# A change to a kernel

A Trainium2 kernel in raw Bass. Each change is traced through the code before it is run; then its result is given, and at the end why.

## The inputs

The reference program's inputs, by name, type and shape:

~~~text
L0_attn_x: float32 [4, 1024, 512]
L0_attn_qn_g: float32 [512]
L0_attn_qn_b: float32 [512]
L0_attn_kvn_g: float32 [512]
L0_attn_kvn_b: float32 [512]
L0_attn_Wq: float32 [512, 512]
L0_attn_bq: float32 [512]
L0_attn_Wkv: float32 [512, 1024]
L0_attn_bkv: float32 [1024]
L0_attn_Wo: float32 [512, 512]
L0_attn_bo: float32 [512]
L0_attn_ln_g: float32 [32]
L0_attn_ln_b: float32 [32]
L0_ffn_w_gate: float32 [2048, 512]
L0_ffn_w_up: float32 [2048, 512]
L0_ffn_w_down: float32 [512, 2048]
L0_c: float32 [4, 512]
L0_wmod: float32 [512, 3072]
~~~

## The kernel

This version passes the check below. Parts that the changes do not touch are left out, as marked.

~~~python
from contextlib import ExitStack
import numpy as np
import concourse.bass as bass
from concourse import mybir
F32 = mybir.dt.float32
F32R = mybir.dt.float32r
ALU = mybir.AluOpType
ACT = mybir.ActivationFunctionType
AX = mybir.AxisListType
P = 128
B = 4
C = 1024
DM = 512
H = 16
HD = DM // H
HID = 2048
KC = DM // P
TB = C // P
NT = B * TB
EPS = 1e-5
MASKED = -1e30
GROUPS = H // 4
THETA = 30000.0
def at_least(eng, sem, value):
    if isinstance(value, int) and value <= 0:
        return
    eng.wait_ge(sem, value)
def pause(nc, eng, spot, data, sem, value):
    eng.wait_ge(sem, value)
    if eng is nc.vector:
        nc.vector.memset(spot, 0.0)
    elif eng is nc.gpsimd:
        nc.gpsimd.tensor_tensor(spot, data, data, ALU.add)
    else:
        nc.scalar.activation(spot, data, ACT.Copy)
def stagger(eng, periods, length, stages):
    last = max(lag for _, lag in stages)
# ... lines 38 to 54 left out
    last = max(lag for _, lag in stages)
# ... lines 56 to 68 left out
def make_identity(nc, pool, ident, ready):
    pool.memset(ident[:], 0.0).then_inc(ready, 1)
    pool.wait_ge(ready, 1)
    pool.affine_select(out=ident[:], in_=ident[:], compare_op=ALU.not_equal, fill=1.0, base=0,
                       pattern=[[-1, P]], channel_multiplier=1).then_inc(ready, 1)
def qkv_stage(nc, args, scratch):
    with ExitStack() as ctx:
        def sb(name, shape, dt=F32):
            return ctx.enter_context(nc.sbuf_tensor(name, shape, dt))
        def sem(name):
            return ctx.enter_context(nc.semaphore(name))
# ... lines 80 to 119 left out
        psT = ctx.enter_context(nc.psum_tensor("a_psT", [P, 2, DM], F32))
        psQ = ctx.enter_context(nc.psum_tensor("a_psQ", [P, 2, 3 * DM], F32))
# ... lines 122 to 144 left out
        def done(b, t):
            return b * TBn + (t + 1)
        def thrice(b, t, n):
            return b * (3 * TBn) + (3 * t + n)
        def first(b, t, at):
            return isinstance(b, int) and b == 0 and t == at
        def late_place(m):
            return slice((m - 2) % 3 * HD, (m - 2) % 3 * HD + B), (m - 2) // 3
# ... lines 153 to 185 left out
            def store(b, t):
                sp.wait_ge(s["qk_ready"], done(b, t))
                sp.wait_ge(s["v_ready"], done(b, t))
                row = scratch["qkv"][bass.ds(b * TB + t, 1)].rearrange("a p n -> p (a n)")
                sp.dma_start(row[:, 0:2 * DM], t2[:, t % 4]).then_inc(stored[t % 4], 16)
                sp.dma_start(row[:, 2 * DM:], v[:, t % 4]).then_inc(stored[t % 4], 16)
# ... lines 192 to 201 left out
        def _(pool):
# ... lines 203 to 208 left out
            def shift_x(b, t):
                pause(nc, pool, spots[:, 4 + t % 4:5 + t % 4], still[:], s["scaled"], done(b, t))
                if first(b, t, 0):
                    pool.wait_ge(small_act, ACT_SHIFT0)
                m = mod1[:].rearrange("p b a n -> p (b a n)")
                pool.tensor_tensor(h[:, t % 4], h[:, t % 4], m[:, bass.ds(b * (2 * DM), DM)], ALU.add).then_inc(s["h_ready"], 1)
            def rotate(b, t):
                pool.wait_ge(s["turns_ready"], done(b, t))
                pool.tensor_tensor(t1[:, t % 4], t1[:, t % 4], t2[:, t % 4], ALU.add).then_inc(s["rotated"], 1)
            def centre(b, t):
                pool.wait_ge(s["means"], done(b, t))
                pool.tensor_tensor(t2[:, t % 4].rearrange("p (h d) -> p h d", d=HD), t1[:, t % 4].rearrange("p (h d) -> p h d", d=HD),
                                   hmean[:, t % 4].unsqueeze(2).broadcast_to([P, 2 * H, HD]), ALU.add).then_inc(s["centred"], 1)
            def norm_heads(b, t):
                pool.wait_ge(s["fac_ready"], done(b, t))
                r = t2[:, t % 4].rearrange("p (h d) -> p h d", d=HD)
                pool.tensor_tensor(r, r, fac[:, t % 4].unsqueeze(2).broadcast_to([P, 2 * H, HD]), ALU.mult).then_inc(s["qk_ready"], 1)
            stagger(pool, B, TB, [(shift_x, 1), (norm_heads, 8), (rotate, 5), (centre, 6)])
        @block.vector
        def _(dve):
# ... lines 229 to 238 left out
            def scale_first():
                dve.wait_ge(small_mm, MM_MOD0)
                dve.tensor_scalar(mod1[:, 0, 1], psQ[:, 1, DM:2 * DM], 1.0, None, ALU.add).then_inc(small_dve, 1)
            def low_weights(k):
                dve.wait_ge(whi_done, k + 1)
                for n, (lo, hi) in enumerate(((0, DM), (DM, 3 * DM))):
                    last = dve.scalar_tensor_tensor(out=wqkv_lo[:, k, lo:hi], in0=w[:, k, lo:hi], scalar=gains[:, n, k:k + 1],
                                                    in1=wqkv_hi[:, k, lo:hi].bitcast(F32), op0=ALU.mult, op1=ALU.subtract)
                last.then_inc(wlo_done, 1)
            def bias_row():
                dve.wait_ge(small_mm, MM_BIAS)
                dve.wait_ge(brow_in, 32)
                dve.tensor_tensor(brow[0:3 * HD], psQ[0:3 * HD, 0, 0:DM], brow[0:3 * HD], ALU.add).then_inc(small_dve, 1)
            def bias_low():
                dve.wait_ge(small_act, ACT_BIAS_HI)
                dve.tensor_tensor(blo[0:3 * HD], brow[0:3 * HD], bias2[0:3 * HD].bitcast(F32), ALU.subtract).then_inc(small_dve, 1)
            def scale_row():
                dve.wait_ge(small_mm, MM_ROWS)
                dve.tensor_scalar(rows1[HD:HD + B], psQ[HD:HD + B, 1, 2 * DM:], 1.0, None, ALU.add).then_inc(small_dve, 1)
            def stat_x(b, t):
                dve.wait_ge(x_in[t % 4], b * (16 * TB // 4) + 16 * (t // 4 + 1))
                dve.bn_stats(stats[:, t % 4, 0], x[:, t % 4]).then_inc(s["st1"], 1)
                pause(nc, dve, spots[:, 2:3], None, s["st1"], done(b, t))
                dve.bn_aggr(mv[:, t % 4, 0], stats[:, t % 4, 0]).then_inc(s["mv1"], 1)
            def norm_x(b, t):
# ... lines 264 to 274 left out
                dve.scalar_tensor_tensor(out=h[:, t % 4], in0=x[:, t % 4], scalar=mv[:, t % 4, 0, 0:1], in1=m[:, bass.ds(b * (2 * DM) + DM, DM)],
                                         op0=ALU.subtract, op1=ALU.mult).then_inc(s["xh"], 1)
                if first(b, t, 0):
                    low_weights(0)
# ... lines 279 to 283 left out
            def stat_h(b, t):
                dve.wait_ge(s["h_ready"], done(b, t))
                dve.bn_stats(stats[:, t % 4, 1], h[:, t % 4]).then_inc(s["st2"], 1)
                pause(nc, dve, spots[:, 3:4], None, s["st2"], done(b, t))
                dve.bn_aggr(mv[:, t % 4, 1], stats[:, t % 4, 1]).then_inc(s["mv2"], 1)
            def norm_h(b, t):
                dve.wait_ge(s["sd2"], done(b, t))
                dve.reciprocal(rs[:, t % 4, 1:2], sd[:, t % 4, 1:2]).then_inc(s["rs2"], 1)
                at_least(dve, s["turned"], done(b, t - 4))
                dve.wait_ge(s["rs2"], done(b, t))
                dve.tensor_scalar(hn[:, t % 4], h[:, t % 4], mv[:, t % 4, 1, 0:1], rs[:, t % 4, 1:2],
                                  ALU.subtract, ALU.mult).then_inc(s["hn_ready"], 1)
                if first(b, t, 0):
                    low_weights(2)
                    low_weights(3)
            def low(b, t):
                dve.wait_ge(s["hi_ready"], done(b, t))
                dve.tensor_tensor(hT_lo[:, t % 2], psT[:, t % 2], hT_hi[:, t % 2].bitcast(F32), ALU.subtract).then_inc(s["lo_ready"], 1)
            def turn(b, t):
# ... lines 303 to 312 left out
                for e in range(2):
                    last = dve.tensor_tensor(o2[:, :, :, e], qk2[:, :, :, 1 - e],
                                             sn[:, :, e].unsqueeze(1).broadcast_to([P, 2 * H, HD // 2]), ALU.mult)
                last.then_inc(s["turns_ready"], 1)
            def means(b, t):
                dve.wait_ge(s["rotated"], done(b, t))
                r = t1[:, t % 4].rearrange("p (h d) -> p h d", d=HD)
                dve.tensor_reduce(hsum[:, t % 4], r, AX.X, ALU.add).then_inc(s["sums"], 1)
                dve.wait_ge(s["sums"], done(b, t))
                dve.tensor_scalar(hmean[:, t % 4], hsum[:, t % 4], -1.0 / HD, None, ALU.mult).then_inc(s["means"], 1)
            def spread(b, t):
                dve.wait_ge(s["squared"], done(b, t))
                dve.tensor_reduce(vsum[:, t % 4], t1[:, t % 4].rearrange("p (h d) -> p h d", d=HD), AX.X, ALU.add)
                dve.tensor_scalar(ms2h[:, t:t + 1], ms2[:, t:t + 1], 1.0 / HD, None, ALU.mult).then_inc(s["rec_ready"], 1)
                dve.wait_ge(s["rec_ready"], thrice(b, t, 1))
                dve.tensor_scalar(den[:, t % 4], vsum[:, t % 4], ms2h[:, t:t + 1], EPS, ALU.mult, ALU.add).then_inc(s["rec_ready"], 1)
                dve.wait_ge(s["rec_ready"], thrice(b, t, 2))
                dve.reciprocal(rec[:, t % 4], den[:, t % 4]).then_inc(s["rec_ready"], 1)
# ... lines 331 to 333 left out
            dve.tensor_scalar(sign[two], late[two], 0.0, 2.0, ALU.is_ge, ALU.mult)
            dve.tensor_scalar(size[two], late[two], -1.0, None, ALU.mult).then_inc(late_step, 1)
            dve.wait_ge(late_step, 1)
            dve.tensor_tensor(size[two], size[two], late[two], ALU.max).then_inc(late_step, 1)
            dve.wait_ge(late_step, 2)
            dve.tensor_scalar(size[two], size[two], 0.25, None, ALU.max).then_inc(late_step, 1)
            dve.wait_ge(late_step, 3)
            dve.scalar_tensor_tensor(out=late[two], in0=sign[two], scalar=-1.0, in1=size[two], op0=ALU.add, op1=ALU.mult).then_inc(late_step, 1)
        @block.scalar
        def _(act):
# ... lines 344 to 349 left out
            def high_weights(k):
                if k == 0:
                    act.wait_ge(w_in, 32)
                    act.wait_ge(gain_in, 32)
                for n, (lo, hi) in enumerate(((0, DM), (DM, 3 * DM))):
                    last = act.activation(wqkv_hi[:, k, lo:hi], w[:, k, lo:hi], ACT.Copy, scale=gains[:, n, k:k + 1])
                last.then_inc(whi_done, 1)
            def shift_first():
                act.wait_ge(small_mm, MM_MOD0)
                act.activation(mod1[:, 0, 0], psQ[:, 1, 0:DM], ACT.Copy).then_inc(small_act, 1)
            def high_bias():
                act.wait_ge(small_dve, DVE_BROW)
                act.wait_ge(cleared, 3)
                act.activation(bias2[0:3 * HD], brow[0:3 * HD], ACT.Copy).then_inc(small_act, 1)
            def shift_row():
                act.wait_ge(small_mm, MM_ROWS)
                act.activation(rows1[0:B], psQ[0:B, 1, 2 * DM:], ACT.Copy).then_inc(small_act, 1)
            def root_x(b, t):
                act.wait_ge(s["mv1"], done(b, t))
                act.activation(sd[:, t % 4, 0:1], mv[:, t % 4, 0, 1:2], ACT.Sqrt, bias=eps[:, 0:1]).then_inc(s["sd1"], 1)
                if first(b, t, 0):
                    high_weights(0)
                    shift_first()
                    high_weights(1)
                if first(b, t, 1):
                    high_weights(2)
                    high_bias()
                    shift_row()
                    high_weights(3)
            def scale_x(b, t):
                act.wait_ge(s["xh"], done(b, t))
                act.activation(h[:, t % 4], h[:, t % 4], ACT.Copy, scale=rs[:, t % 4, 0:1]).then_inc(s["scaled"], 1)
            def square_h(b, t):
                act.wait_ge(s["h_ready"], done(b, t))
                at_least(act, s["ssq"], done(b, t - 1))
                act.activation(junk[:], h[:, t % 4], ACT.Square, scale=float(HD) ** -0.25,
                               accum_out=ms2[:, t:t + 1]).then_inc(s["ssq"], 1)
            def root_h(b, t):
                act.wait_ge(s["mv2"], done(b, t))
                act.activation(sd[:, t % 4, 1:2], mv[:, t % 4, 1, 1:2], ACT.Sqrt, bias=eps[:, 0:1]).then_inc(s["sd2"], 1)
            def high(b, t):
                act.wait_ge(s["turned"], done(b, t))
                at_least(act, s["qkv_mm"], done(b, t - 2))
                act.activation(hT_hi[:, t % 2], psT[:, t % 2], ACT.Copy).then_inc(s["hi_ready"], 1)
            def take_v(b, t):
                act.wait_ge(s["qkv_mm"], done(b, t))
                at_least(act, stored[t % 4], b * (32 * TB // 4) + 32 * (t // 4))
                act.activation(v[:, t % 4], psQ[:, t % 2, 2 * DM:], ACT.Copy).then_inc(s["v_ready"], 1)
            def square_heads(b, t):
                act.wait_ge(s["centred"], done(b, t))
                act.activation(t1[:, t % 4], t2[:, t % 4], ACT.Square).then_inc(s["squared"], 1)
            def factor(b, t):
                act.wait_ge(s["rec_ready"], thrice(b, t, 3))
                act.activation(fac[:, t % 4], rec[:, t % 4], ACT.Sqrt, scale=ms2[:, t:t + 1]).then_inc(s["fac_ready"], 1)
            stagger(act, B, TB, [(scale_x, 1), (high, 3), (root_h, 2), (root_x, 0), (take_v, 5), (square_h, 2), (square_heads, 6), (factor, 7)])
            act.wait_ge(small_mm, MM_LATE)
# ... lines 406 to 412 left out
        def _(pe):
            pe.wait_ge(silu_done, 1)
            pe.wait_ge(wmod_in[0], 16)
            for m in (1, 0):
                for k in range(KC):
                    mm = pe.matmul(psQ[:, 1, m * DM:(m + 1) * DM], c_wide[:, k], wmod[:, k, m * DM:(m + 1) * DM],
                                   start=(k == 0), stop=(k == KC - 1))
            mm.then_inc(small_mm, 1)
            pe.wait_ge(w_in, 32)
            pe.wait_ge(widened, 1)
            for k in range(KC):
                for m in range(3):
                    mm = pe.matmul(psQ[m * HD:(m + 1) * HD, 0, 0:DM], shifts_wide[:, min(m, 1), k], w[:, k, m * DM:(m + 1) * DM],
                                   start=(k == 0), stop=(k == KC - 1), skip_group_check=True)
            mm.then_inc(small_mm, 1)
            pe.wait_ge(silu_done, 2)
            for k in range(KC):
                for m in range(2):
                    mm = pe.matmul(psQ[m * HD:m * HD + B, 1, 2 * DM:], c_silu[:, k], wmod[:, k, m * DM:(m + 1) * DM],
                                   start=(k == 0), stop=(k == KC - 1), skip_group_check=True)
            mm.then_inc(small_mm, 1)
            pe.wait_ge(s["ident_ready"], 2)
            def turn_h(b, t):
                pe.wait_ge(s["hn_ready"], done(b, t))
                at_least(pe, s["lo_ready"], done(b, t - 2))
                for k in range(KC):
                    last = pe.transpose(psT[:, t % 2, k * P:(k + 1) * P], hn[:, t % 4, k * P:(k + 1) * P], ident[:])
                last.then_inc(s["turned"], 1)
            def product(b, t):
                pe.wait_ge(s["lo_ready"], done(b, t))
# ... lines 443 to 451 left out
                for m in range(3):
# ... lines 453 to 464 left out
                    last = pe.matmul(out, chosen[:, m], bias2[:], start=False, stop=True)
                last.then_inc(s["qkv_mm"], 1)
            stagger(pe, B, TB, [(turn_h, 3), (product, 4)])
            pe.wait_ge(wmod_in[1], 16)
            pe.wait_ge(s["turns_ready"], NT - 1)
            pe.wait_ge(s["v_ready"], NT - 1)
            for k in range(KC):
                for m in range(2, 6):
                    at, n = late_place(m)
                    mm = pe.matmul(psQ[at, 0, n * DM:(n + 1) * DM], c_silu[:, k], wmod[:, k, m * DM:(m + 1) * DM],
                                   start=(k == 0), stop=(k == KC - 1), skip_group_check=True)
            mm.then_inc(small_mm, 1)
def attention_stage(nc, args, scratch):
    NG = B * GROUPS
    HALF = TB // 2
    W = HALF * P
    ROWS = 3 * HD
    NR = ROWS + 2
    ITEMS = [(p, t, n) for p in range(2) for t in range(TB) for n in range(t // HALF + 1)]
    BLOCKS = [(half, kb) for half in range(2) for kb in range((half + 1) * HALF)]
    NI, NW = len(ITEMS), len(BLOCKS)
    assert NI == 2 * NW
    SHIFT_LAG = NW + 2
    BUFS = 3
    def unit(k):
        return k // NW, k % NW
    def score_at(k):
        n, w = unit(k)
        return (n, w) if 0 <= n < NG else None
    def prep_at(k):
        n, w = unit(k)
        return (n + 1, (1, 3).index(w)) if -1 <= n < NG - 1 and w in (1, 3) else None
    def peaks_at(k):
        n, w = unit(k)
        return n - 1 if 1 <= n <= NG and w == 0 else None
    def shift_at(k):
        n, w = unit(k - SHIFT_LAG)
        return (n, w) if 0 <= n < NG else None
    def weigh_at(k):
        return shift_at(k - 1)
    def take_at(k):
        at = shift_at(k - 2)
        return (at[0], BLOCKS[at[1]][0]) if at and BLOCKS[at[1]][1] == (BLOCKS[at[1]][0] + 1) * HALF - 1 else None
    STEPS = range(-NW, NG * NW + SHIFT_LAG + NW + 6)
    turns = []
    for k in STEPS:
        if score_at(k):
            turns += [("score", NI * score_at(k)[0] + 2 * score_at(k)[1] + i) for i in range(2)]
        if prep_at(k):
            turns.append(("prep", 2 * prep_at(k)[0] + prep_at(k)[1]))
        if peaks_at(k) is not None:
            turns.append(("peaks", peaks_at(k)))
    order = {what: i for i, what in enumerate(turns)}
    with ExitStack() as ctx:
        def sb(name, shape, dt=F32):
            return ctx.enter_context(nc.sbuf_tensor(name, shape, dt))
        def sem(name):
            return ctx.enter_context(nc.semaphore(name))
        ident = sb("b_ident", [P, P])
        ident_r = sb("b_ident_r", [P, P], F32R)
        mask = sb("b_mask", [P, P])
        mask_r = sb("b_mask_r", [P, P], F32R)
        ones = sb("b_ones", [P, HD])
        land = sb("b_land", [P, 2, TB, P])
        v = sb("b_v", [P, 2, TB, P])
        whole = sb("b_whole", [P, C])
        halves = sb("b_halves", [P, 4, C], F32R)
        ln = sb("b_ln", [P, 2])
        ln_q = sb("b_ln_q", [P, 2])
        stack = sb("b_stack", [P, BUFS, 2, 4, C], F32R)
        top = sb("b_top", [P, 2, 2, 4 * TB])
        least = sb("b_least", [P, 4 * TB])
        peaks = sb("b_peaks", [P, P])
        peak_rows = sb("b_peak_rows", [8 * TB, P])
        probT = sb("b_probT", [P, 3, 4, W])
        sums = sb("b_sums", [P, 2, C])
        few = sb("b_few", [P, 2, C // HD])
        att = sb("b_att", [P, 2, C])
        psA = ctx.enter_context(nc.psum_tensor("b_psA", [P, 2, 2, W], F32))
        psB = ctx.enter_context(nc.psum_tensor("b_psB", [P, 2, W], F32))
        psO = ctx.enter_context(nc.psum_tensor("b_psO", [P, W], F32))
        psL = ctx.enter_context(nc.psum_tensor("b_psL", [P, W], F32))
        names = ("mask_in ln_ready whole ident_ready consts k_ones qk_in v_in turned hi_done lo_done scored maxed peaks_ready "
                 "peaks_turned peaks_copied peaks_in shifted expd weighed summed taken_o taken_l sums_out few_in inverted few_out "
                 "wide_in scaled end_inverted end_scaled").split()
        s = {n: sem("b_" + n) for n in names}
        stack_in = [sem(f"b_stack_in{j}") for j in range(4)]
        stored = sem("b_stored")
        block = ctx.enter_context(nc.Block())
        def slot(what, i):
            return psA[:, order[(what, i)] % 2]
        def slot_free(pe, what, i):
            at = order[(what, i)] - 2
            if at >= 0:
                before, n = turns[at]
                pe.wait_ge(s[{"score": "maxed", "prep": "whole", "peaks": "peaks_copied"}[before]], n + 1)
        @block.sync
        def _(sp):
            def rows_of(n):
                src = scratch["qkv"].ap().rearrange("(b t) p n -> b p t n", t=TB)
                return src[n // GROUPS]
            def load(n):
                at_least(sp, s["turned"], 2 * n)
                at = n % GROUPS * P
                for m in (1, 0):
                    sp.dma_start(land[:, m], rows_of(n)[:, :, at + m * DM:at + m * DM + P]).then_inc(s["qk_in"], 16)
            def load_v(n):
                at_least(sp, s["weighed"], NW * (n - 1))
                at = n % GROUPS * P + 2 * DM
                sp.dma_start(v[:, n % 2], rows_of(n)[:, :, at:at + P]).then_inc(s["v_in"], 16)
            def lay_stacks(n):
                at_least(sp, s["shifted"], 4 * NW * (n - BUFS + 1))
                sp.wait_ge(s["lo_done"], 2 * n + 2)
                for j in range(4):
                    for r, pair in enumerate((slice(0, 4, 3), slice(2, 4), slice(0, 2))):
                        sp.dma_start(stack[r * HD:(r + 1) * HD, n % BUFS, :, j].bitcast(F32),
                                     halves[j * HD:(j + 1) * HD, pair].bitcast(F32)).then_inc(stack_in[j], 16)
            def lay_peaks(n):
                sp.wait_ge(s["peaks_copied"], n + 1)
                for hl in range(2):
                    dst = stack[ROWS + hl:ROWS + hl + 1, n % BUFS, 1].rearrange("a j (t p) -> a (j t) p", p=P)
                    sp.dma_start(dst.bitcast(F32), peak_rows[hl * 4 * TB:(hl + 1) * 4 * TB, :]).then_inc(s["peaks_in"], 16)
            def store(n):
                if n < NG - 1:
                    sp.wait_ge(s["scaled"], n + 1)
                else:
                    sp.wait_ge(s["end_scaled"], 1)
                dst = scratch["att"][n // GROUPS * TB:(n // GROUPS + 1) * TB, :, n % GROUPS, :].rearrange("t p q -> p t q")
                sp.dma_start(dst, att[:, n % 2].rearrange("p (t q) -> p t q", q=P)).then_inc(stored, 16)
            load(0)
            for j in range(4):
                for n, name in enumerate(("ln_g", "ln_b")):
                    sp.dma_start(ln[j * HD:(j + 1) * HD, n:n + 1], args[name].rearrange("(d a) -> d a", a=1)).then_inc(s["mask_in"], 16)
            sp.dma_start(mask[:], args["mask"]).then_inc(s["mask_in"], 16)
            for k in STEPS:
                n, w = unit(k)
# ... lines 601 to 612 left out
        def _(pool):
# ... lines 614 to 619 left out
            def high(n, m):
                pool.wait_ge(s["whole"], 2 * n + m + 1)
                if m == 0:
                    for j in range(4):
                        at_least(pool, stack_in[j], 48 * n)
                pool.tensor_scalar(halves[:, 3 if m else 0], whole[:], 1.0, 1.0, ALU.mult, ALU.mult).then_inc(s["hi_done"], 1)
            def normalise(n):
                pool.wait_ge(s["taken_l"], 2 * n + 2)
# ... lines 628 to 633 left out
                for j in range(4):
                    pool.dma_start(sums[j * HD:(j + 1) * HD, n % 2], scratch["sums"][1, j:j + 1].broadcast_to([HD, C])).then_inc(s["wide_in"], 16)
                pool.wait_ge(s["wide_in"], 64 * n + 64)
                pool.wait_ge(s["taken_o"], 2 * n + 2)
                pool.tensor_tensor(att[:, n % 2], att[:, n % 2], sums[:, n % 2], ALU.mult).then_inc(s["scaled"], 1)
            for k in STEPS:
                if prep_at(k):
                    high(*prep_at(k))
                at = take_at(k)
                if at and at[1] == 1 and at[0] < NG - 1:
                    normalise(at[0])
        @block.tensor
        def _(pe):
            pe.wait_ge(s["ident_ready"], 2)
            def prepare(n, m):
                if m == 0:
                    pe.wait_ge(s["qk_in"], 32 * n + 32)
                slot_free(pe, "prep", 2 * n + m)
                out = slot("prep", 2 * n + m).rearrange("p a w -> p (a w)")
                for t in range(TB):
                    mm = pe.transpose(out[:, t * P:(t + 1) * P], land[:, 1 - m, t], ident[:])
                mm.then_inc(s["turned"], 1)
            def score(n, i):
                p, t, m = ITEMS[i]
                if n == 0 and i == 0:
                    pe.wait_ge(s["consts"], 4)
                if t == 0:
                    for j in (2 * p, 2 * p + 1):
                        pe.wait_ge(stack_in[j], 48 * n + 48)
                slot_free(pe, "score", NI * n + i)
                out = slot("score", NI * n + i)
                lo, hi = m * W, min((m + 1) * W, (t + 1) * P)
                for h in range(2):
                    j = 2 * p + h
                    mm = pe.matmul(out[:, h, 0:hi - lo], stack[0:ROWS, n % BUFS, 1, j, t * P:(t + 1) * P],
                                   stack[0:ROWS, n % BUFS, 0, j, lo:hi], start=True, stop=True)
                    if hi == (t + 1) * P:
                        mm = pe.matmul(out[:, h, hi - lo - P:hi - lo], ident_r[:], mask_r[:], start=False, stop=True,
                                       skip_group_check=True)
                mm.then_inc(s["scored"], 1)
            def turn_peaks(n):
                pe.wait_ge(s["peaks_ready"], 3 * n + 3)
                slot_free(pe, "peaks", n)
                pe.transpose(slot("peaks", n)[:, 0, 0:P], peaks[:], ident[:]).then_inc(s["peaks_turned"], 1)
            def shift(n, w, j):
                half, kb = BLOCKS[w]
                i = 4 * (NW * n + w) + j
                if w == 0 and j == 0:
                    pe.wait_ge(s["peaks_in"], 32 * n + 32)
                    pe.wait_ge(s["k_ones"], 1 + BUFS)
                at_least(pe, s["expd"], i - 1)
                first = max(kb, half * HALF)
                cols = slice(0, (half + 1) * W - first * P)
                mm = pe.matmul(psB[:, i % 2, cols], stack[0:NR, n % BUFS, 0, j, kb * P:(kb + 1) * P],
                               stack[0:NR, n % BUFS, 1, j, first * P:(half + 1) * W], start=True, stop=True)
                if first == kb:
                    mm = pe.matmul(psB[:, i % 2, 0:P], mask_r[:], ident_r[:], start=False, stop=True, skip_group_check=True)
                mm.then_inc(s["shifted"], 1)
            def weigh(n, w, summing):
                half, kb = BLOCKS[w]
                if not summing:
                    pe.wait_ge(s["expd"], 4 * (NW * n + w) + 4)
                    if w == 0:
                        pe.wait_ge(s["v_in"], 16 * n + 16)
                if kb == 0:
                    at_least(pe, s["taken_l" if summing else "taken_o"], 2 * n + half)
                first = max(kb, half * HALF)
                out = psL if summing else psO
                for j in range(4):
                    rows = slice(j * HD, (j + 1) * HD)
                    mm = pe.matmul(out[rows, (first - half * HALF) * P:W], ones[:] if summing else v[:, n % 2, kb, rows],
                                   probT[:, (NW * n + w) % 3, j, 0:(half + 1) * W - first * P],
                                   start=(kb == 0), stop=(kb == (half + 1) * HALF - 1), skip_group_check=True)
                mm.then_inc(s["summed" if summing else "weighed"], 1)
            for k in STEPS:
                for i in range(2):
                    if shift_at(k):
                        shift(*shift_at(k), 2 * i)
                        shift(*shift_at(k), 2 * i + 1)
                    if i == 0 and score_at(k):
                        n, w = score_at(k)
                        score(n, 2 * w)
                        score(n, 2 * w + 1)
                if prep_at(k):
                    prepare(*prep_at(k))
                if peaks_at(k) is not None:
                    turn_peaks(peaks_at(k))
                if weigh_at(k):
                    weigh(*weigh_at(k), False)
                    weigh(*weigh_at(k), True)
        @block.vector
        def _(dve):
            dve.wait_ge(s["mask_in"], 16 * 9)
            dve.tensor_copy(mask_r[:], mask[:]).then_inc(s["consts"], 1)
            dve.wait_ge(s["ident_ready"], 2)
            dve.tensor_copy(ident_r[:], ident[:]).then_inc(s["consts"], 1)
            dve.memset(top[:], 3.0e38).then_inc(s["consts"], 1)
            dve.memset(peaks[:], 0.0).then_inc(s["consts"], 1)
            dve.tensor_scalar(ln_q[:], ln[:], float(HD) ** -0.5, None, ALU.mult).then_inc(s["ln_ready"], 1)
            dve.wait_ge(s["consts"], 4)
            def low(n, m):
                dve.wait_ge(s["hi_done"], 2 * n + m + 1)
                hi, lo = (halves[:, 3], halves[:, 1]) if m else (halves[:, 0], halves[:, 2])
                dve.tensor_tensor(lo, whole[:], hi.bitcast(F32), ALU.subtract).then_inc(s["lo_done"], 1)
            def peak(n, i):
                p, t, m = ITEMS[i]
                dve.wait_ge(s["scored"], NI * n + i + 1)
                width = min(W, (t + 1) * P - m * W)
                out = top[:, n % 2, m].rearrange("p (j t) -> p j t", t=TB)[:, 2 * p:2 * p + 2, t]
                dve.tensor_reduce(out, slot("score", NI * n + i)[:, :, 0:width], AX.X, ALU.max, negate=True).then_inc(s["maxed"], 1)
            def gather(n):
                dve.wait_ge(s["maxed"], NI * (n + 1))
                at_least(dve, s["peaks_turned"], n)
                dve.tensor_tensor(least[:], top[:, n % 2, 0], top[:, n % 2, 1], ALU.min).then_inc(s["peaks_ready"], 1)
                dve.wait_ge(s["peaks_ready"], 3 * n + 1)
                hi = peaks[:, 0:4 * TB]
                dve.tensor_copy(hi.bitcast(F32R), least[:]).then_inc(s["peaks_ready"], 1)
                dve.wait_ge(s["peaks_ready"], 3 * n + 2)
                dve.tensor_tensor(peaks[:, 4 * TB:8 * TB].bitcast(F32R), least[:], hi, ALU.subtract).then_inc(s["peaks_ready"], 1)
            def take(n, half):
                dve.wait_ge(s["weighed"], NW * n + (HALF if half == 0 else NW))
                at_least(dve, s["scaled"], n - 1)
                at_least(dve, stored, 16 * (n - 1))
                dve.tensor_copy(att[:, n % 2, half * W:(half + 1) * W], psO[:]).then_inc(s["taken_o"], 1)
            def finish(half):
                n = NG - 1
                cols = slice(half * W, (half + 1) * W)
                dve.wait_ge(s["taken_l"], 2 * n + half + 1)
                dve.reciprocal(sums[:, n % 2, cols], sums[:, n % 2, cols]).then_inc(s["end_inverted"], 1)
                dve.wait_ge(s["taken_o"], 2 * n + half + 1)
                dve.wait_ge(s["end_inverted"], half + 1)
                mul = dve.tensor_tensor(att[:, n % 2, cols], att[:, n % 2, cols], sums[:, n % 2, cols], ALU.mult)
                if half == 1:
                    mul.then_inc(s["end_scaled"], 1)
            for k in STEPS:
                if take_at(k):
                    take(*take_at(k))
                for i in range(2):
                    if score_at(k):
                        n, w = score_at(k)
                        peak(n, 2 * w + i)
                if score_at(k) and score_at(k)[1] == NW - 1:
                    gather(score_at(k)[0])
                if prep_at(k):
                    low(*prep_at(k))
                at = take_at(k - 5)
                if at and at[1] == 1 and at[0] < NG - 1:
                    dve.wait_ge(s["few_in"], 16 * at[0] + 16)
                    dve.reciprocal(few[:, 1], few[:, 0]).then_inc(s["inverted"], 1)
                at = take_at(k)
                if at and at[0] == NG - 1:
                    finish(at[1])
        @block.scalar
        def _(act):
            act.wait_ge(s["ln_ready"], 1)
            def widen(n, m):
                c = ln_q if m else ln
                at_least(act, s["lo_done"], 2 * n + m)
                act.wait_ge(s["turned"], 2 * n + m + 1)
                act.activation(whole[:], slot("prep", 2 * n + m).rearrange("p a w -> p (a w)"), ACT.Identity,
                               scale=c[:, 0:1], bias=c[:, 1:2]).then_inc(s["whole"], 1)
            def exponent(n, w, j):
                half, kb = BLOCKS[w]
                i = 4 * (NW * n + w) + j
                act.wait_ge(s["shifted"], i + 1)
                if j == 0:
                    at_least(act, s["summed"], NW * n + w - 2)
                    at_least(act, s["weighed"], NW * n + w - 2)
                width = (half + 1) * W - max(kb, half * HALF) * P
                act.activation(probT[:, (NW * n + w) % 3, j, 0:width], psB[:, i % 2, 0:width], ACT.Exp).then_inc(s["expd"], 1)
            def copy_peaks(n):
                act.wait_ge(s["peaks_turned"], n + 1)
                at_least(act, s["peaks_in"], 32 * n)
                act.activation(peak_rows[:], slot("peaks", n)[0:8 * TB, 0, 0:P], ACT.Copy).then_inc(s["peaks_copied"], 1)
            def take(n, half):
                act.wait_ge(s["summed"], NW * n + (HALF if half == 0 else NW))
                at_least(act, s["scaled"], n - 1)
                act.activation(sums[:, n % 2, half * W:(half + 1) * W], psL[:], ACT.Copy).then_inc(s["taken_l"], 1)
# ... lines 812 to 821 left out
def project_stage(nc, args, scratch, w_hi, w_lo):
    PIECE = HID // 4
    with ExitStack() as ctx:
        def sb(name, shape, dt=F32):
            return ctx.enter_context(nc.sbuf_tensor(name, shape, dt))
        def sem(name):
            return ctx.enter_context(nc.semaphore(name))
# ... lines 829 to 851 left out
        psP = ctx.enter_context(nc.psum_tensor("p_psP", [P, 2, DM], F32))
        psT = ctx.enter_context(nc.psum_tensor("p_psT", [P, 2, DM], F32))
# ... lines 854 to 862 left out
        def done(b, t):
            return b * TB + (t + 1)
        def uses(b, t):
            return b * (16 * TB // 4) + 16 * (t // 4 + 1)
# ... lines 867 to 872 left out
            def load(b, t):
                at_least(sp, s["at_lo"], done(b, t - 4))
                at_least(sp, s["x1"], done(b, t - 4))
                src = scratch["att"][bass.ds(b * TB + t, 1)].rearrange("a p k q -> p (a k) q")
                sp.dma_start(at[:, t % 4], src).then_inc(at_in[t % 4], 16)
                sp.dma_start(x[:, t % 4], args["x"][bass.ds(b * TB + t, 1)].rearrange("a p n -> p (a n)")).then_inc(x_in[t % 4], 16)
            def store(b, t):
                sp.wait_ge(s["x1"], done(b, t))
                sp.dma_start(scratch["x1"][bass.ds(b * TB + t, 1)].rearrange("a p n -> p (a n)"), x1[:, t % 4]).then_inc(x1_out[t % 4], 16)
            def store_h2(b, t):
                sp.wait_ge(s["h2_ready"], done(b, t))
                dst = scratch["h2"][bass.ds(b * TB + t, 1)].rearrange("a p k q -> p (a k) q")
                sp.dma_start(dst, h2[:, t % 4]).then_inc(h2_out[t % 4], 16)
# ... lines 886 to 890 left out
        def _(pool):
# ... lines 892 to 898 left out
            PIECES = [(k, m, h) for k in range(KC) for m in range(2) for h in range(4)]
            def load_piece(n):
                k, m, h = PIECES[n]
                at_least(pool, s["piece_lo"], n - 1)
                src = args["wu_t" if m else "wg_t"][k * P:(k + 1) * P, h * PIECE:(h + 1) * PIECE]
                pool.dma_start(wland[:, n % 2], src).then_inc(piece_in[n % 2], 16)
            load_piece(0)
            for n, (k, m, h) in enumerate(PIECES):
# ... lines 907 to 909 left out
                pool.wait_ge(piece_in[n % 2], 16 * (n // 2 + 1))
                pool.tensor_scalar(w_hi[:, m, k, cols], wland[:, n % 2], 1.0, 1.0, ALU.mult, ALU.mult).then_inc(s["piece_hi"], 1)
                pool.wait_ge(s["piece_hi"], n + 1)
                pool.tensor_tensor(w_lo[:, m, k, cols], wland[:, n % 2], w_hi[:, m, k, cols].bitcast(F32), ALU.subtract).then_inc(s["piece_lo"], 1)
        @block.scalar
        def _(act):
# ... lines 916 to 918 left out
            def high(b, t):
                act.wait_ge(at_in[t % 4], uses(b, t))
                at_least(act, s["projected"], done(b, t - 2))
                act.activation(at_hi[:, t % 2], at[:, t % 4], ACT.Copy).then_inc(s["at_hi"], 1)
            def root(b, t):
                act.wait_ge(s["mv"], done(b, t))
                act.activation(sd[:, t % 4:t % 4 + 1], mv[:, t % 4, 1:2], ACT.Sqrt, bias=eps[:, 0:1]).then_inc(s["sd"], 1)
            def modulate(b, t):
                at_least(act, h2_out[t % 4], uses(b, t - 4))
                pause(nc, act, spots[:, t % 2:t % 2 + 1], psT[0:1, t % 2, 0:1], s["turned"], done(b, t))
                for k in range(KC):
                    m = [mod2[:, n].rearrange("p b k -> p (b k)")[:, bass.ds(b * KC + k, 1)] for n in range(2)]
                    last = act.activation(h2[:, t % 4, k], psT[:, t % 2, k * P:(k + 1) * P], ACT.Identity, bias=m[0], scale=m[1])
                last.then_inc(s["h2_ready"], 1)
            act.wait_ge(s["mod_in"], 16 * 2 * B)
            stagger(act, B, TB, [(root, 3), (high, 0), (modulate, 4)])
        @block.vector
        def _(dve):
# ... lines 937 to 949 left out
            def low(b, t):
                dve.wait_ge(s["at_hi"], done(b, t))
                dve.tensor_tensor(at_lo[:, t % 2], at[:, t % 4], at_hi[:, t % 2].bitcast(F32), ALU.subtract).then_inc(s["at_lo"], 1)
            def residual(b, t):
                dve.wait_ge(s["projected"], done(b, t))
                g = gate[:].rearrange("p b n -> p (b n)")[:, bass.ds(b * DM, DM)]
                dve.tensor_tensor(gated[:, t % 2], psP[:, t % 2], g, ALU.mult).then_inc(s["gated"], 1)
                dve.wait_ge(x_in[t % 4], uses(b, t))
                at_least(dve, x1_out[t % 4], uses(b, t - 4))
                dve.wait_ge(s["gated"], done(b, t))
                dve.tensor_tensor(x1[:, t % 4], gated[:, t % 2], x[:, t % 4], ALU.add).then_inc(s["x1"], 1)
                dve.wait_ge(s["x1"], done(b, t))
                dve.bn_stats(stats[:, t % 4], x1[:, t % 4]).then_inc(s["st"], 1)
                pause(nc, dve, spots[:, 2:3], None, s["st"], done(b, t))
                dve.bn_aggr(mv[:, t % 4], stats[:, t % 4]).then_inc(s["mv"], 1)
            def norm(b, t):
                dve.wait_ge(s["sd"], done(b, t))
                dve.reciprocal(rs[:, t % 4:t % 4 + 1], sd[:, t % 4:t % 4 + 1]).then_inc(s["rs"], 1)
                at_least(dve, s["turned"], done(b, t - 2))
                dve.wait_ge(s["rs"], done(b, t))
                dve.tensor_scalar(xh[:, t % 2], x1[:, t % 4], mv[:, t % 4, 0:1], rs[:, t % 4:t % 4 + 1],
                                  ALU.subtract, ALU.mult).then_inc(s["xh"], 1)
            dve.wait_ge(s["gate_in"], 16 * B)
            stagger(dve, B, TB, [(norm, 3), (residual, 2), (low, 0)])
        @block.tensor
        def _(pe):
# ... lines 976 to 979 left out
            def project(b, t):
                pe.wait_ge(s["at_lo"], done(b, t))
                at_least(pe, s["gated"], done(b, t - 2))
                out = psP[:, t % 2]
                pe.matmul(out, ones_r[:], bias2[:], start=True, stop=False)
                for k in range(KC):
                    pe.matmul(out, at_hi[:, t % 2, k], wo_hi[:, k], start=False, stop=False)
                    pe.matmul(out, at_hi[:, t % 2, k], wo_lo[:, k], start=False, stop=False)
                    last = pe.matmul(out, at_lo[:, t % 2, k], wo_hi[:, k], start=False, stop=(k == KC - 1))
                last.then_inc(s["projected"], 1)
            def turn(b, t):
                pe.wait_ge(s["xh"], done(b, t))
                at_least(pe, s["h2_ready"], done(b, t - 2))
                for k in range(KC):
                    last = pe.transpose(psT[:, t % 2, k * P:(k + 1) * P], xh[:, t % 2, k * P:(k + 1) * P], ident[:])
                last.then_inc(s["turned"], 1)
            stagger(pe, B, TB, [(project, 1), (turn, 3)])
def ffn_stage(nc, args, scratch, w_hi, w_lo, out):
    NB = NT // 4
    T = 4 * P
    HC = HID // P
    NU = NB * HC
    with ExitStack() as ctx:
        def sb(name, shape, dt=F32):
            return ctx.enter_context(nc.sbuf_tensor(name, shape, dt))
        def sem(name):
            return ctx.enter_context(nc.semaphore(name))
# ... lines 1007 to 1018 left out
        psG = ctx.enter_context(nc.psum_tensor("f_psG", [P, 2, T], F32))
        psU = ctx.enter_context(nc.psum_tensor("f_psU", [P, 2, T], F32))
        psD = ctx.enter_context(nc.psum_tensor("f_psD", [P, 4, DM], F32))
# ... lines 1022 to 1031 left out
        def _(sp):
            def load_h(i):
                at_least(sp, s["h_lo"], KC * i)
                at_least(sp, out_done, 64 * (i - 1))
                sp.dma_start(land[:], scratch["h2"][i * 4:(i + 1) * 4].rearrange("t p k q -> p t k q")).then_inc(s["h_in"], 16)
            def load_wd(u):
                at_least(sp, s["wd_lo"], u - 1)
                c = u % HC
                sp.dma_start(wd[:, u % 2], args["wd_t"][c * P:(c + 1) * P, :]).then_inc(wd_in[u % 2], 16)
            def load_x1(i):
                sp.wait_ge(s["h_lo"], KC * min(i + 2, NB))
                at_least(sp, out_done, 64 * i)
                src = scratch["x1"].ap().rearrange("(i t) p n -> i p t n", t=4)
                sp.dma_start(land[:].rearrange("p t k q -> p t (k q)"), src[i]).then_inc(x1_in, 16)
                if i % 2 == 0:
                    at_least(sp, s["scaled"], 4 * i)
                    src = scratch["mod"][i // 2:i // 2 + 1, 5, :]
                    sp.dma_start(gate[:], src.broadcast_to([P, DM])).then_inc(gate_in, 16)
            def store(i):
                for t in range(4):
                    sp.wait_ge(s["final"], 4 * i + t + 1)
                    sp.dma_start(out[i * 4 + t:i * 4 + t + 1].rearrange("a p n -> p (a n)"), x1[:, t]).then_inc(out_done, 16)
# ... lines 1054 to 1066 left out
        def _(pool):
            for u in range(NU):
                at_least(pool, s["down"], u - 1)
                pool.wait_ge(wd_in[u % 2], 16 * (u // 2 + 1))
                pool.tensor_scalar(wd_hi[:, u % 2], wd[:, u % 2], 1.0, 1.0, ALU.mult, ALU.mult).then_inc(s["wd_hi"], 1)
                pool.wait_ge(s["wd_hi"], u + 1)
                pool.tensor_tensor(wd_lo[:, u % 2], wd[:, u % 2], wd_hi[:, u % 2].bitcast(F32), ALU.subtract).then_inc(s["wd_lo"], 1)
        @block.scalar
        def _(act):
            def split_h(i, k):
                if k == 0:
                    act.wait_ge(s["h_in"], 16 * i + 16)
                    at_least(act, s["up_mm"], HC * (i - 1))
                act.activation(hT_hi[:, i % 2, k].rearrange("p (t q) -> p t q", q=P), land[:, :, k], ACT.Copy).then_inc(s["h_hi"], 1)
            def high(u):
                act.wait_ge(s["gu"], u + 1)
                at_least(act, s["down"], u - 1)
                act.activation(gu_hi[:, u % 2], gu[:, u % 2], ACT.Copy).then_inc(s["gu_hi"], 1)
            def gated(u):
                act.wait_ge(s["gate_mm"], u + 1)
                at_least(act, s["gu"], u - 1)
                act.activation(silu[:, u % 2], psG[:, u % 2], ACT.Silu).then_inc(s["silu"], 1)
# ... lines 1089 to 1100 left out
            def split_h(i, k):
                dve.wait_ge(s["h_hi"], KC * i + k + 1)
                whole, hi, lo = land[:, :, k], *[x[:, i % 2, k].rearrange("p (t q) -> p t q", q=P) for x in (hT_hi, hT_lo)]
                dve.tensor_tensor(lo, whole, hi.bitcast(F32), ALU.subtract).then_inc(s["h_lo"], 1)
            def product(u):
                dve.wait_ge(s["up_mm"], u + 1)
                dve.wait_ge(s["silu"], u + 1)
                at_least(dve, s["gu_hi"], u - 1)
                dve.tensor_tensor(gu[:, u % 2], psU[:, u % 2], silu[:, u % 2], ALU.mult).then_inc(s["gu"], 1)
            def low(u):
                dve.wait_ge(s["gu_hi"], u + 1)
                dve.tensor_tensor(gu_lo[:, u % 2], gu[:, u % 2], gu_hi[:, u % 2].bitcast(F32), ALU.subtract).then_inc(s["gu_lo"], 1)
            def scale(i, t):
                if t == 0:
                    dve.wait_ge(gate_in, 16 * (i // 2 + 1))
                    at_least(dve, s["final"], 4 * i)
                if t < 3:
                    dve.wait_ge(s["down_t"], 3 * i + t + 1)
                else:
                    dve.wait_ge(s["down"], HC * (i + 1))
                dve.tensor_tensor(scaled[:, t], psD[:, t], gate[:], ALU.mult).then_inc(s["scaled"], 1)
            def add(i, t):
                dve.wait_ge(x1_in, 16 * i + 16)
                dve.wait_ge(s["scaled"], 4 * i + t + 1)
                dve.tensor_tensor(x1[:, t], x1[:, t], scaled[:, t], ALU.add).then_inc(s["final"], 1)
# ... lines 1126 to 1159 left out
            def matrix(u, m):
                i, c = u // HC, u % HC
                out_c = (psG, psU)[m][:, u % 2]
                cols = slice(c * P, (c + 1) * P)
                for k in range(KC):
                    if c == 0 and m == 0:
                        pe.wait_ge(s["h_lo"], KC * i + k + 1)
                    hi, lo = hT_hi[:, i % 2, k], hT_lo[:, i % 2, k]
                    pe.matmul(out_c, w_hi[:, m, k, cols], hi, start=(k == 0), stop=False)
                    pe.matmul(out_c, w_lo[:, m, k, cols], hi, start=False, stop=False)
                    mm = pe.matmul(out_c, w_hi[:, m, k, cols], lo, start=False, stop=(k == KC - 1))
                mm.then_inc(s["up_mm" if m else "gate_mm"], 1)
# ... lines 1172 to 1179 left out
def layer(nc, args, out):
    scratch = {
        "mod": nc.dram_tensor("mod_d", [B, 6, DM], F32),
        "qkv": nc.dram_tensor("qkv_d", [NT, P, 3 * DM], F32),
        "sums": nc.dram_tensor("sums_d", [2, 4, C], F32),
        "att": nc.dram_tensor("att_d", [NT, P, KC, P], F32),
        "x1": nc.dram_tensor("x1_d", [NT, P, DM], F32),
        "h2": nc.dram_tensor("h2_d", [NT, P, KC, P], F32),
    }
    with ExitStack() as ctx:
        qkv_stage(nc, args, scratch)
        attention_stage(nc, args, scratch)
        w_hi = ctx.enter_context(nc.sbuf_tensor("w_hi", [P, 2, KC, HID], F32R))
        w_lo = ctx.enter_context(nc.sbuf_tensor("w_lo", [P, 2, KC, HID], F32R))
        project_stage(nc, args, scratch, w_hi, w_lo)
        ffn_stage(nc, args, scratch, w_hi, w_lo, out)
def rotary_tables():
    freqs = (np.arange(0, HD, 2, dtype=np.float32) / np.float32(HD)) * np.log(np.float32(THETA))
    ang = np.arange(C, dtype=np.float32)[:, None] * freqs[None, :].astype(np.float32)
    cos, sin = np.cos(ang), np.sin(ang)
    return (np.stack([cos, cos], -1).reshape(C, HD).astype(np.float32),
            np.stack([-sin, sin], -1).reshape(C, HD).astype(np.float32))
def columns(v):
    return np.moveaxis(v.reshape(KC, P, *v.shape[1:]), 0, 1)
def kernel(**inputs):
# ... lines 1205 to 1218 left out
    for name, value in data.items():
        arrays["in_" + name] = np.ascontiguousarray(value)
        args[name] = nc.dram_tensor("in_" + name, value.shape, F32, kind="ExternalInput").ap()
    out = nc.dram_tensor("out", [NT, P, DM], F32, kind="ExternalOutput").ap()
# ... lines 1223 to 1226 left out
~~~

## The check

Each version is built for the chip and then run in the instruction-level simulator with its race detector on. The run must end, and the outputs must be finite and agree with the reference within bounds. A version can fail by a data race, a semaphore race, a deadlock, NaN or inf, wrong values, a read of memory that it has not written, or a refusal by the build. The simulator fills memory that was never written with NaN and refuses most reads of bytes that still belong to an earlier tile.

## Change 1, to the kernel above

~~~diff
--- before.py
+++ after.py
@@ -533,6 +533,8 @@
         ln_q = sb("b_ln_q", [P, 2])
         stack = sb("b_stack", [P, BUFS, 2, 4, C], F32R)
         top = sb("b_top", [P, 2, 2, 4 * TB])
+        corner = sb("b_corner", [P, 2, 4 * TB])
+        masked = sb("b_masked", [P, 4, P])
         least = sb("b_least", [P, 4 * TB])
         peaks = sb("b_peaks", [P, P])
         peak_rows = sb("b_peak_rows", [8 * TB, P])
@@ -667,12 +669,9 @@
                     j = 2 * p + h
                     mm = pe.matmul(out[:, h, 0:hi - lo], stack[0:ROWS, n % BUFS, 1, j, t * P:(t + 1) * P],
                                    stack[0:ROWS, n % BUFS, 0, j, lo:hi], start=True, stop=True)
-                    if hi == (t + 1) * P:
-                        mm = pe.matmul(out[:, h, hi - lo - P:hi - lo], ident_r[:], mask_r[:], start=False, stop=True,
-                                       skip_group_check=True)
                 mm.then_inc(s["scored"], 1)
             def turn_peaks(n):
-                pe.wait_ge(s["peaks_ready"], 3 * n + 3)
+                pe.wait_ge(s["peaks_ready"], 4 * n + 4)
                 slot_free(pe, "peaks", n)
                 pe.transpose(slot("peaks", n)[:, 0, 0:P], peaks[:], ident[:]).then_inc(s["peaks_turned"], 1)
             def shift(n, w, j):
@@ -739,16 +738,28 @@
                 p, t, m = ITEMS[i]
                 dve.wait_ge(s["scored"], NI * n + i + 1)
                 width = min(W, (t + 1) * P - m * W)
-                out = top[:, n % 2, m].rearrange("p (j t) -> p j t", t=TB)[:, 2 * p:2 * p + 2, t]
-                dve.tensor_reduce(out, slot("score", NI * n + i)[:, :, 0:width], AX.X, ALU.max, negate=True).then_inc(s["maxed"], 1)
+                into = top[:, n % 2, m].rearrange("p (j t) -> p j t", t=TB)[:, 2 * p:2 * p + 2, t]
+                tile = slot("score", NI * n + i)
+                if width == (t + 1) * P - m * W:
+                    width -= P
+                    at_least(dve, s["maxed"], NI * n + i - 1)
+                    for h in range(2):
+                        j = (2 * p + h) * TB + t
+                        last = dve.tensor_tensor_reduce(out=masked[:, 2 * (i % 2) + h], in0=tile[:, h, width:width + P], in1=mask[:], scale=1.0, scalar=-3.0e38,
+                                                        op0=ALU.add, op1=ALU.max, accum_out=corner[:, n % 2, j:j + 1])
+                if width:
+                    last = dve.tensor_reduce(into, tile[:, :, 0:width], AX.X, ALU.max, negate=True)
+                last.then_inc(s["maxed"], 1)
             def gather(n):
                 dve.wait_ge(s["maxed"], NI * (n + 1))
                 at_least(dve, s["peaks_turned"], n)
                 dve.tensor_tensor(least[:], top[:, n % 2, 0], top[:, n % 2, 1], ALU.min).then_inc(s["peaks_ready"], 1)
-                dve.wait_ge(s["peaks_ready"], 3 * n + 1)
+                dve.wait_ge(s["peaks_ready"], 4 * n + 1)
+                dve.scalar_tensor_tensor(out=least[:], in0=corner[:, n % 2], scalar=-1.0, in1=least[:], op0=ALU.mult, op1=ALU.min).then_inc(s["peaks_ready"], 1)
+                dve.wait_ge(s["peaks_ready"], 4 * n + 2)
                 hi = peaks[:, 0:4 * TB]
                 dve.tensor_copy(hi.bitcast(F32R), least[:]).then_inc(s["peaks_ready"], 1)
-                dve.wait_ge(s["peaks_ready"], 3 * n + 2)
+                dve.wait_ge(s["peaks_ready"], 4 * n + 3)
                 dve.tensor_tensor(peaks[:, 4 * TB:8 * TB].bitcast(F32R), least[:], hi, ALU.subtract).then_inc(s["peaks_ready"], 1)
             def take(n, half):
                 dve.wait_ge(s["weighed"], NW * n + (HALF if half == 0 else NW))
~~~

### Trace

1. The hunks in order.
 - Hunk 1 adds SBUF `corner` [P,2,4*TB], 256 bytes per partition, and `masked` [P,4,P], 2048 bytes.
 - Hunk 2 removes the `ident_r`/`mask_r` matmul from `score`, which writes psA. `turn_peaks` now waits for `peaks_ready` at `4 * n + 4`.
 - Hunk 3 rewrites `peak`: diagonal items run two `tensor_tensor_reduce` over the last 128 columns into `masked` and `corner`, then a `tensor_reduce` over the remaining width, if any. `gather` gains a `scalar_tensor_tensor` and a fourth `peaks_ready` increment.

2. Space. The printed attention buffers: four 512-byte squares and `ones` give 2176. `land` and `v` make 18560, `whole` 22656, `halves` 39040, `ln`/`ln_q` 39056, and `stack` (3·2·4·1024·4 = 98304) 137360. `top`, `least`, `peaks` and `peak_rows` bring 139024, `probT` 163600, `sums` 171792, `few` 172048, `att` 180240. The additions bring 182544 bytes, against about 212992 usable. `w_hi` and `w_lo` are allocated after this stage returns, so they are not part of the sum. It fits, with room for padding.

3. Item table. W = 512, TB = 8, so per p there are 4 + 8 = 12 items and NI = 24. The old mask condition was `hi == (t + 1) * P`, with hi = min((m+1)·512, (t+1)·128). The new one is `width == (t + 1) * P - m * W`, with width = min(512, (t+1)·128 − 512m).
 - t=0, m=0: 128 = 128, diagonal, width becomes 0.
 - t=3, m=0: 512 = 512, diagonal, 384 remain.
 - t=4, m=0: 512 against 640, not diagonal. t=4, m=1: 128 = 128, diagonal, 0 remain.
 - t=7, m=1: 512 = 512, diagonal, 384 remain.
 The old and new conditions select the same items, and the slice `width:width + P` is the old `hi - lo - P:hi - lo`.

4. Is the mask the right way round? The removed matmul took `ident_r` as stationary and `mask_r` as moving operand. The Trainium skill's TensorE page gives `lhsT.T @ rhs`, so it added `mask_r` itself. The new `in1=mask[:]` adds the same matrix. The transposed use in `shift` remains, with `mask_r` stationary, and its mask does not depend on the removed matmul.

5. Is PSUM accumulation still well formed? Each h writes its own 512-column bank of the slot with `start=True, stop=True`. The second h supplies `mm` for `.then_inc(s["scored"], 1)`. No wait was removed with the matmul; `pe.wait_ge(s["consts"], 4)` stays and still precedes the first `shift` use of `mask_r`.

6. Is everything written before it is read? When t=0 or (t=4, m=1), nothing writes `top`. Those places keep `dve.memset(top[:], 3.0e38)`, which covers both n%2 halves and is awaited by `dve.wait_ge(s["consts"], 4)`. No other item writes those places. `corner` gets column j = (2p+h)·8 + t. Each t has exactly one diagonal item per p, and h runs over 2, so all 32 columns are filled before `gather` waits for `maxed` at 24(n+1). `mask` is loaded under `dve.wait_ge(s["mask_in"], 16 * 9)`: eight ln loads plus one mask load make 144.

7. Is `last` always bound? A non-diagonal item has width 512, so the reduce binds it. A diagonal item binds it in the h loop, and the reduce replaces it when width remains. Every item therefore increments `maxed` once.

8. Does that increment cover the unmarked `tensor_tensor_reduce` instructions before it? The skill's TensorE page calls VectorE's queue strict FIFO, and its VectorE page describes each op draining before the next starts. That page also warns that drain does not make a dependent read safe. Here, however, the trailing reduce reads neither `masked` nor `corner`; the consumer waits on the later instruction's completion. `spread` has the same form in use: an unmarked reduce to `vsum`, then a wait on the following `tensor_scalar`. PSUM reuse also follows from `maxed`: PE awaits n+1 through `slot_free`, after the last of three reads of the slot.

9. Reuse of `masked`. Item i uses entries 2·(i%2)+h. `at_least(dve, s["maxed"], NI * n + i - 1)` means items through global index 24n+i−2 are complete.
 - n=0: i=0 and i=1 skip the wait, and their entries have had no earlier writer; i=2 needs maxed ≥ 1, so item 0 is complete.
 - n=5, i=0: 119 required, so index 118 is done, the same parity since NI is even.
 - Last group n=15, i=23: 382 required, index 381 done, same parity.
 Item i−1 uses the other two entries. The wait is on increments from earlier instructions of the same engine, issued in item order, so it cannot block for ever.

10. Reuse of `corner`. Group n+2 rewrites the half that group n read. The read in `gather(n)` increments `peaks_ready` to 4n+2, and DVE waits for that before the copy to `hi`, hence before group n+2. That closes it.

11. `gather` counts. For n=0: the min gives 1, the wait for 1 precedes the in-place `scalar_tensor_tensor`, which gives 2; the wait for 2 precedes the copy, giving 3; the wait for 3 precedes the subtraction, giving 4. PE waits for 4. For n=15 the values are 61 to 64 and PE waits for 64. The next `gather` overwrites `least` after `peaks_turned` reaches n+1, which follows all four increments. The in-place operand has identical input and output patterns.

12. Values. `top` holds negated maxima, so `least` is the smallest negated maximum. `corner` holds the plain maximum; times −1 and then min gives the same convention. At t=0, min(3e38, −corner) selects the finite corner. A row's corner includes its unmasked diagonal; masked entries stay near −1e30 and are finite, above the seed −3.0e38. With `scale=1.0` the sum is unchanged. A negated stale value does not enter.

13. Operand legality. Each `tensor_tensor_reduce` has one PSUM input and one SBUF input, both [P,128] fp32, and the skill's PSUM page limits VectorE to one PSUM tensor input. Output and accumulator are SBUF, and the accumulator is one [P,1] column. The new `scalar_tensor_tensor` has two full-partition SBUF inputs in the same start quadrant. The Trainium skill does not describe `tensor_tensor_reduce` itself, so its exact seed and scale semantics remain a residual risk.

14. Weighing. No certain fault appeared. The riskiest access is the unmarked accumulator write to `corner`, closed for its reader by `dve.wait_ge(s["maxed"], NI * (n + 1))`; the reuse of `masked` is closed by the added `at_least`. The forecast is a pass, with the main doubt on the builder's and simulator's treatment of the new instruction.

Verdict before the run: it passes the check (chance of passing: 77 in 100).

### Result

The version passed the check. It also gave the right result on a Trainium2 chip.

## Why change 1 passed

A near version failed with a data race:

~~~text
RaceCondition: Single-core race (core 0)
WRITE(b_masked) without proper synchronization with prior op WRITE(b_masked) which is DVE instruction #672, but this WRITE is only synchronized with DVE instructions through #671.
Prior Instruction I-8793 : DVE TENSOR_TENSOR_REDUCE_ADD_MAX wait:S[b_scored]>=1 out=[dt.float32@b_masked_set:[[256, 128], [1, 128]], dt.float32@b_corner_set:[[64, 128], [1, 1]]] in=[dt.float32@b_psA_set:[[2048, 128], [1, 128]], dt.float32@b_mask_set:[[128, 128], [1, 128]], -300000000000000000000000000000000000000, 1] isa_opcode=174 verify=True op_name=TENSOR_TENSOR_REDUCE_ADD_MAX rd1_en=True subdim=0 shape=CustomDveShape.TTSS imm2=0.0 row=1 perf_max=0 stateful=False 
[cut]
~~~

From that version to this one:

~~~diff
--- before.py
+++ after.py
@@ -535,5 +535,5 @@
         top = sb("b_top", [P, 2, 2, 4 * TB])
         corner = sb("b_corner", [P, 2, 4 * TB])
-        masked = sb("b_masked", [P, 2, P])
+        masked = sb("b_masked", [P, 4, P])
         least = sb("b_least", [P, 4 * TB])
         peaks = sb("b_peaks", [P, P])
@@ -743,7 +743,8 @@
                 if width == (t + 1) * P - m * W:
                     width -= P
+                    at_least(dve, s["maxed"], NI * n + i - 1)
                     for h in range(2):
                         j = (2 * p + h) * TB + t
-                        last = dve.tensor_tensor_reduce(out=masked[:, h], in0=tile[:, h, width:width + P], in1=mask[:], scale=1.0, scalar=-3.0e38,
+                        last = dve.tensor_tensor_reduce(out=masked[:, 2 * (i % 2) + h], in0=tile[:, h, width:width + P], in1=mask[:], scale=1.0, scalar=-3.0e38,
                                                         op0=ALU.add, op1=ALU.max, accum_out=corner[:, n % 2, j:j + 1])
                 if width:
~~~

The weakest place is `masked`, a scratch buffer that nothing reads. Every diagonal item overwrites it, and the early items 0, 1, 2 and 3 are all diagonal.

The near version had two entries, `out=masked[:, h]`, and no wait on `maxed` in `peak`. Its message names an instruction with `wait:S[b_scored]>=1` that wrote `b_masked` and `b_corner` as DVE instruction #672. That fits item 0, h = 0. The later write is not named; it is likely item 1, h = 0, which reuses `masked[:, 0]` and was synchronized only through #671. Program order on the engine did not satisfy the checker.

The passing version changes two things together. `masked[:, 2 * (i % 2) + h]` gives neighbouring items different entries. `at_least(dve, s["maxed"], NI * n + i - 1)` makes every item through i−2, and so the previous user of those entries, complete first. Item 2 waits for 1, so item 0 is done. Group 15, item 23 waits for 382, so index 381 is done.

The deciding rule comes from the message: two VectorE writes of the same bytes need a wait or an explicit drain between them, though one engine makes both. Harm from the near version on a chip was not run.

The trace in hindsight. The forecast was right. Step 9 decided it: its values 1, 119 and 382 recount correctly, and equal parity across groups follows from NI = 24.

Step 8 has two false phrases. "each op draining before the next starts" drops the VectorE page's qualification that a next op that is not held starts earlier. "after the last of three reads of the slot" holds only for diagonal items with width left; t=0 and (t=4, m=1) make two reads, and a non-diagonal item makes one. The conclusion stands, since the item's last instruction carries the `maxed` increment.

Step 12 rests on the mask's contents, which are not printed. Step 13's risk from the seed and scale of `tensor_tensor_reduce` did not show in this kernel: values were right in the simulator and on the chip, though the row peak cancels in the softmax, so they do not prove the exact semantics.

To carry over. When a change adds a scratch output that successive VectorE instructions overwrite, check that before each reuse a wait or an explicit drain covers the previous write of those same bytes, even if nothing reads them; with a wait, count the entries against its lag.
